# Vector-engine transpose added ahead of gate and up weight dequantisation in the setup block

A Trainium2 kernel in raw Bass, reviewed for correctness before it was run.

## The reference

~~~python
import numpy as np
import jax
import jax.numpy as jnp
def _softmax(x, axis=-1):
    return jax.nn.softmax(x, axis=axis)
def _gelu(x):
    return jax.nn.gelu(x, approximate=True)
def _silu(x):
    return jax.nn.silu(x)
def _sigmoid(x):
    return jax.nn.sigmoid(x)
def _layernorm(x, axis=-1, eps=1e-05):
    m = jnp.mean(x, axis=axis, keepdims=True)
    v = jnp.var(x, axis=axis, keepdims=True)
    return (x - m) / jnp.sqrt(v + eps)
def _scatter_add(tgt, idx, src, axis=0):
    return tgt.at[idx].add(src)
def _segment_sum(src, seg, n):
    return jax.ops.segment_sum(src, seg, n)
kernel_name = 'mk_macaron_d1_jaxref_r8_30e8dd'
def setup_inputs(seed: int=0):
    np.random.seed(seed)
    _w = jnp.asarray
    def _L0_attn_setup():
        import jax, jax.numpy as jnp
        import numpy as np
        B, T, D = (4, 256, 128)
        NUM_HEADS, HEAD_DIM = (16, 64)
        ROPE_THETA = 10000.0
        def precompute_freqs_cis(dim, max_seq_len, theta=10000.0):
            inv_freq = 1.0 / theta ** (jnp.arange(0, dim, 2, dtype=jnp.float32) / dim)
            freqs = jnp.outer(jnp.arange(max_seq_len, dtype=jnp.float32), inv_freq)
            return (jnp.cos(freqs), jnp.sin(freqs))
        def apply_rotary_emb(x, cos, sin):
            c = cos[None, None, :, :]
            s = sin[None, None, :, :]
            x1, x2 = jnp.split(x.astype(jnp.float32), 2, axis=-1)
            return jnp.concatenate([x1 * c - x2 * s, x1 * s + x2 * c], axis=-1).astype(x.dtype)
        key = jax.random.key(seed)
        ks = jax.random.split(key, 5)
        scale = 1.0 / np.sqrt(D)
        return {'x': jax.random.normal(ks[0], (B, T, D), dtype=jnp.float32), 'wq': jax.random.normal(ks[1], (NUM_HEADS * HEAD_DIM, D), dtype=jnp.float32) * scale, 'wk': jax.random.normal(ks[2], (NUM_HEADS * HEAD_DIM, D), dtype=jnp.float32) * scale, 'wv': jax.random.normal(ks[3], (NUM_HEADS * HEAD_DIM, D), dtype=jnp.float32) * scale, 'wo': jax.random.normal(ks[4], (D, NUM_HEADS * HEAD_DIM), dtype=jnp.float32) * scale}
    _L0_attn_in = _L0_attn_setup()
    def _L0_ffn_setup():
        import jax, jax.numpy as jnp
        import numpy as np
        DIM = 128
        HIDDEN = 384
        SCALE = 1.0 / 127.0
        def _dequant(w_int, dtype):
            return w_int.astype(dtype) * jnp.asarray(SCALE, dtype)
        key = jax.random.key(seed)
        k_x, k_g, k_u, k_d = jax.random.split(key, 4)
        x = jax.random.normal(k_x, (4, 256, DIM), dtype=jnp.float32)
        w_gate = jax.random.randint(k_g, (HIDDEN, DIM), -127, 128, dtype=jnp.int32)
        w_up = jax.random.randint(k_u, (HIDDEN, DIM), -127, 128, dtype=jnp.int32)
        w_down = jax.random.randint(k_d, (DIM, HIDDEN), -127, 128, dtype=jnp.int32)
        return {'x': x, 'w_gate': w_gate, 'w_up': w_up, 'w_down': w_down}
    _L0_ffn_in = _L0_ffn_setup()
    _d = {'L0_attn_x': _L0_attn_in['x'], 'L0_attn_wq': _L0_attn_in['wq'], 'L0_attn_wk': _L0_attn_in['wk'], 'L0_attn_wv': _L0_attn_in['wv'], 'L0_attn_wo': _L0_attn_in['wo'], 'L0_ffn_w_gate': _L0_ffn_in['w_gate'], 'L0_ffn_w_up': _L0_ffn_in['w_up'], 'L0_ffn_w_down': _L0_ffn_in['w_down']}
    _x0 = _d['L0_attn_x']
    _d['L0_attn_x'] = jax.random.normal(jax.random.fold_in(jax.random.key(seed), 1), (4, 1024, 128), dtype=_x0.dtype)
    del _x0
    return _d
def reference(L0_attn_x, L0_attn_wq, L0_attn_wk, L0_attn_wv, L0_attn_wo, L0_ffn_w_gate, L0_ffn_w_up, L0_ffn_w_down):
    def _L0_attn_ref(x, wq, wk, wv, wo):
        import jax, jax.numpy as jnp
        import numpy as np
        B, T, D = (4, 256, 128)
        NUM_HEADS, HEAD_DIM = (16, 64)
        ROPE_THETA = 10000.0
        def precompute_freqs_cis(dim, max_seq_len, theta=10000.0):
            inv_freq = 1.0 / theta ** (jnp.arange(0, dim, 2, dtype=jnp.float32) / dim)
            freqs = jnp.outer(jnp.arange(max_seq_len, dtype=jnp.float32), inv_freq)
            return (jnp.cos(freqs), jnp.sin(freqs))
        def apply_rotary_emb(x, cos, sin):
            c = cos[None, None, :, :]
            s = sin[None, None, :, :]
            x1, x2 = jnp.split(x.astype(jnp.float32), 2, axis=-1)
            return jnp.concatenate([x1 * c - x2 * s, x1 * s + x2 * c], axis=-1).astype(x.dtype)
        batch, seq_len, _ = x.shape
        q = jnp.einsum('btd,od->bto', x, wq, preferred_element_type=jnp.float32)
        k = jnp.einsum('btd,od->bto', x, wk, preferred_element_type=jnp.float32)
        v = jnp.einsum('btd,od->bto', x, wv, preferred_element_type=jnp.float32)
        q = q.reshape(batch, seq_len, NUM_HEADS, HEAD_DIM).transpose(0, 2, 1, 3)
        k = k.reshape(batch, seq_len, NUM_HEADS, HEAD_DIM).transpose(0, 2, 1, 3)
        v = v.reshape(batch, seq_len, NUM_HEADS, HEAD_DIM).transpose(0, 2, 1, 3)
        cos, sin = precompute_freqs_cis(HEAD_DIM, seq_len, ROPE_THETA)
        q = apply_rotary_emb(q, cos, sin)
        k = apply_rotary_emb(k, cos, sin)
        scale = jnp.asarray(HEAD_DIM ** (-0.5), dtype=jnp.float32)
        scores = jnp.einsum('bhid,bhjd->bhij', q, k, preferred_element_type=jnp.float32) * scale
        causal = jnp.tril(jnp.ones((seq_len, seq_len), dtype=bool))
        scores = jnp.where(causal, scores, -jnp.inf)
        probs = jax.nn.softmax(scores, axis=-1).astype(x.dtype)
        out = jnp.einsum('bhij,bhjd->bhid', probs, v, preferred_element_type=jnp.float32).astype(x.dtype)
        out = out.transpose(0, 2, 1, 3).reshape(batch, seq_len, NUM_HEADS * HEAD_DIM)
        out = jnp.einsum('btd,od->bto', out, wo, preferred_element_type=jnp.float32)
        return out
    def _L0_ffn_ref(x, w_gate, w_up, w_down):
        import jax, jax.numpy as jnp
        import numpy as np
        DIM = 128
        HIDDEN = 384
        SCALE = 1.0 / 127.0
        def _dequant(w_int, dtype):
            return w_int.astype(dtype) * jnp.asarray(SCALE, dtype)
        wg = _dequant(w_gate, x.dtype)
        wu = _dequant(w_up, x.dtype)
        wd = _dequant(w_down, x.dtype)
        gate = jnp.einsum('bsd,hd->bsh', x, wg)
        up = jnp.einsum('bsd,hd->bsh', x, wu)
        h = jax.nn.silu(gate) * up
        return jnp.einsum('bsh,dh->bsd', h, wd)
    x = L0_attn_x
    x = x + 0.5 * _L0_ffn_ref(_layernorm(x, axis=-1), L0_ffn_w_gate, L0_ffn_w_up, L0_ffn_w_down)
    x = x + _L0_attn_ref(_layernorm(x, axis=-1), L0_attn_wq, L0_attn_wk, L0_attn_wv, L0_attn_wo)
    x = x + 0.5 * _L0_ffn_ref(_layernorm(x, axis=-1), L0_ffn_w_gate, L0_ffn_w_up, L0_ffn_w_down)
    return x
_drawn_inputs = setup_inputs
def setup_inputs(seed=0):
    import zlib
    import numpy as np
    out = dict(_drawn_inputs(seed))
    spreads = {}
    factors = {'L0_attn_wq': 8.0, 'L0_attn_wk': 8.0, 'L0_attn_wv': 8.0, 'L0_attn_wo': 8.0}
    for name, (base, spread) in spreads.items():
        noise = np.random.default_rng([zlib.crc32(name.encode()), seed]).standard_normal(out[name].shape)
        drawn = base * np.exp(spread * noise) if base else spread * noise
        out[name] = jnp.asarray(drawn.astype(out[name].dtype))
    for name, factor in factors.items():
        out[name] = (out[name] * factor).astype(out[name].dtype)
    return out
~~~

## The kernel before

This version passed the check below.

Parts that the change does not touch are left out, as marked.

~~~python
import concourse.bass as bass
from concourse import mybir
from collections import namedtuple
from contextlib import ExitStack
F32 = mybir.dt.float32
F32R = mybir.dt.float32r
INT32 = mybir.dt.int32
ACT = mybir.ActivationFunctionType
ALU = mybir.AluOpType
AX = mybir.AxisListType
BATCH, SEQ, DIM = 4, 1024, 128
HEADS, HEAD_DIM, HIDDEN = 16, 64, 384
TOKENS = BATCH * SEQ
ROPE_THETA = 10000.0
EPS = 1e-5
DEQUANT = 1.0 / 127.0
SCORE_SCALE = HEAD_DIM ** -0.5
P = 128
CHUNK = 512
N_CHUNKS = TOKENS // CHUNK
FF_TILES = HIDDEN // P
PAIRS = HEADS // 2
ALL_PAIRS = BATCH * PAIRS
BLOCKS = SEQ // P
HALF = HEAD_DIM // 2
MASKED = 1e30
EXP_AND_LN = "natural_log_exp_and_others"
# ... lines 28 to 32 left out
def some(count):
    return not isinstance(count, int) or count > 0
def settle(engine):
    engine.nop(nofuse=True)
def for_each(engine, count, body):
# ... lines 38 to 118 left out
def macaron_half(nc, tag, x, x_rest_arrived, weights, mean_of, eps_col, mem_a, mem_b, banks, xn_out,
                 x_out, stored, ahead, o, early):
    (gate_high, gate_low), (up_high, up_low), w_down = weights
    with ExitStack() as ctx:
        def sem(name):
            return ctx.enter_context(nc.semaphore(f"{tag}_{name}"))
        def sb(name, shape, dt=F32):
            return ctx.enter_context(nc.sbuf_tensor(f"{tag}_{name}", shape, dt))
# ... lines 127 to 147 left out
        FIRST_V = (0, 1, 3, 2)
        K = FF_TILES
        PAIRS_OF_CHUNKS = N_CHUNKS // 2
# ... lines 151 to 160 left out
        with nc.Block() as block:
# ... lines 162 to 323 left out
            def xn_parts_of_b(engine, unit, c, u, last_sent):
# ... lines 325 to 327 left out
                if some(last_sent):
                    engine.wait_ge(stored[u], last_sent)
                settle(engine)
                unit.tensor_copy(xn_b_parts[u][:, 0, :], xn_b[u]).then_inc(xn_b_high_done, 1)
                engine.wait_ge(xn_b_high_done, c + 1)
# ... lines 333 to 408 left out
            if norm_b:
                @block.gpsimd
                def _(pool):
                    def body(i):
                        for u in range(2):
                            c = 2 * i + u
                            pool.wait_ge(low_done, c + 5)
                            settle(pool)
                            xn_parts_of_b(pool, nc.gpsimd, c, u, 16 * i)
                    def last_body(i):
                        for u in range(2):
                            xn_parts_of_b(pool, nc.gpsimd, 2 * i + u, u, 16 * i)
                            if u == 0:
                                pool.wait_ge(o.high_done, 1)
                                settle(pool)
                                low_half(nc.gpsimd, o, 0)
                    pool.wait_ge(low_done, 2)
# ... lines 426 to 486 left out
def attention(nc, x, last_xn, xn_dram, xn_stored, inv_dram, wo_pairs, ahead_of, o, constants,
# ... lines 488 to 492 left out
    with ctx:
        def sb(name, shape, dt=F32):
            return ctx.enter_context(nc.sbuf_tensor(name, shape, dt))
        def sem(name):
            return ctx.enter_context(nc.semaphore(name))
# ... lines 498 to 504 left out
        TILES = [(0, 1, 6, 7), (2, 3, 4, 5)]
        OFFSET = [[P * sum(b + 1 for b in tiles[:r]) for r in range(4)] for tiles in TILES]
        WIDTH = P * sum(b + 1 for b in TILES[0])
        UNITS = [(h, r) for h in range(2) for r in (3, 2, 1, 0)]
        NU = 2 * len(UNITS)
        KEYS = [tiles[3] + 1 for tiles in TILES]
        NK = sum(KEYS)
        TURNS = [[(0, (0,)), (0, (1,)), (1, (0,)), (1, (1,))] + [(j, (0, 1)) for j in range(2, 8)],
                 [(j, (h,)) for j in range(4) for h in range(2)] + [(4, (0, 1)), (5, (0, 1))]]
        RING = [[0, 1, 2, 3, 4, 5, 7, 9, 10, 11], [12, 13, 14, 15, 16, 17, 18, 19, 21, 23]]
        RING_SUM, RING_OUT = [6, 20], [22, 8]
        NR = 24
        N_QK, N_LOW = 16 * 8, 16 * 2
# ... lines 518 to 533 left out
        AHEAD_UNITS = [(0, n) for n in range(6)] + [(None, n) for n in range(4)] + [(1, n) for n in range(6)]
# ... lines 535 to 738 left out
        def _(act):
# ... lines 740 to 746 left out
            def exponential(p, g, k):
                h, r = UNITS[k]
                col = slice(4 * h + r, 4 * h + r + 1)
                act.wait_ge(scores_taken, unit(p, g, k))
                settle(act)
                own = part_of_probs(g, k)
                nc.scalar.activation(own, own, ACT.Exp, bias=neg_max[g][:, col], scale=-1.0,
# ... lines 754 to 837 left out
        def _(dve):
# ... lines 839 to 841 left out
            def max_of(p, g, k):
# ... lines 843 to 847 left out
                x0, x1 = scores_at(g, k)
                settle(dve)
                nc.vector.tensor_tensor_reduce(out=part_of_probs(g, k), in0=wide_banks[k % 2][:, x0:x1],
                                               in1=tri_mask[:, SEQ - (x1 - x0):], scale=1.0, scalar=3e38, op0=ALU.add,
# ... lines 852 to 945 left out
            for u in range(2):
                pair(ALL_PAIRS // 2 - 1, u, False, True)
            normalise(ALL_PAIRS - 1, 1)
            add_to_x(BATCH - 1, 1, 0, ALL_PAIRS)
        @block.gpsimd
        def _(pool):
            def rope_half(p2, u, c, ahead=False):
                done = 2 * (2 * p2 + u) + c
                pool.wait_ge(proj_free, (9, 16)[c] if ahead else proj_unit(p2, u, 3 * c + 2))
                pool.wait_ge(low_done, done)
                settle(pool)
                sum_half(nc.gpsimd, o)
                pool.wait_ge(sum_done, done + 1)
                if c == 0:
                    for half in range(2):
                        pool.wait_ge(filled_qk[1 - u][half], N_QK * (p2 + u))
                    pool.wait_ge(filled_low[1 - u], N_LOW * (p2 + u))
                settle(pool)
                cols = slice(c * CHUNK, (c + 1) * CHUNK)
                nc.gpsimd.tensor_copy(o.parts[:, 0, :, cols], o.rotated[:]).then_inc(high_done, 1)
                pool.wait_ge(high_done, done + 1)
                settle(pool)
                low_half(nc.gpsimd, o, c)
            def pair(i, u):
                for c in range(2):
                    rope_half(i + 1, u, c)
            for h in range(2):
                nc.gpsimd.memset(k_low[1][h][HEAD_DIM:P, :].bitcast(F32), 0.0).then_inc(zeros_done, 1)
            pool.wait_ge(zeros_done, 4)
            for c in range(2):
                rope_half(0, 1, c, ahead=True)
            for u in range(2):
                pair(0, u)
            with pool.Fori(1, ALL_PAIRS // 2 - 1) as i:
                for u in range(2):
                    pair(i, u)
        @block.sync
        def _(sp):
            def load_qk(w_index):
                sp.dma_start(w_qk[:].bitcast(F32), w_split[w_index][:, :, 0:256]).then_inc(qk_loaded, 16)
            def load_v(w_index):
                sp.dma_start(w_v[:].bitcast(F32), w_split[w_index][:, :, 256:512]).then_inc(v_loaded, 16)
            def load_xn(batch):
                sp.dma_start(xn_cur[:].bitcast(F32), xn_dram[:, :, bass.ds(batch * SEQ, SEQ)]).then_inc(xn_loaded, 16)
            def load_wo(u, w_index):
                sp.dma_start(wo_cur[:, u, :], wo_pairs[w_index]).then_inc(wo_loaded[u], 16)
            def may_fill(p):
                sp.wait_ge(low_done, 2 * p + 2)
                settle(sp)
                sp.wait_ge(scores_full, NU * (p - 1))
            def copy_v(p, quad, u):
                if some(p):
                    sp.wait_ge(proj_free, v_unit(quad, 3))
                    settle(sp)
                    if some(NK * (p - 1)):
                        sp.wait_ge(out_step, NK * (p - 1))
                sp.dma_start(v_cur[:, u, :, :], v_stage[:, :, u * P:(u + 1) * P]).then_inc(v_copied[u], 16)
            def send_inv(p, g):
                at = RING_SUM[g]
                sp.wait_ge(ring_free[at % 2], bank_count(p, at))
                sp.dma_start(inv_dram[g], inv_rows[g][:]).then_inc(inv_sent[g], 16)
            def spread_inv(p, g):
                sp.wait_ge(inv_sent[g], 16 * (p + 1))
                if some(p):
                    settle(sp)
                    sp.wait_ge(head_done, 2 * p + g - 1)
                for h in range(2):
                    sp.dma_start(inv_sum[g][HEAD_DIM * h:HEAD_DIM * (h + 1), :].rearrange("d (r q) -> d r q", r=4),
                                 inv_dram[g].rearrange("(h r) q -> h r q", h=2)[h:h + 1].to_broadcast([HEAD_DIM, 4, P])
                                 ).then_inc(inv_spread[g], 16)
            def pair(i, u, first, last):
                p = 2 * i + u
                has_next = not (last and u == 1)
                if has_next and not (first and u == 0):
                    may_fill(p + 1)
                    for c in range(2):
                        for h in range(2):
                            fill_qk(sp, o, 1 - u, c, h)
                send_inv(p, 0)
                if has_next and not (first and u == 0):
                    for h in range(2):
                        fill_low(sp, o, 1 - u, h)
                spread_inv(p, 0)
                if has_next:
                    copy_v(p + 1, i + u, 1 - u)
                    if not (first and u == 0):
                        sp.wait_ge(ring_full, ring_count(p, RING_OUT[1]))
                    load_wo(1 - u, (2 * i + u + 1) % PAIRS)
                    if not (last or (last is None and u == 1)):
                        sp.wait_ge(proj_full, proj_unit(i + 1, u, 5))
                        load_qk((2 * i + u + 3) % PAIRS)
                    if u == 1 and not (last or last is None):
                        load_v((2 * i + 4) % PAIRS)
                        load_xn((2 * i + 4) // PAIRS)
                send_inv(p, 1)
                spread_inv(p, 1)
            copy_v(0, 0, 0)
            load_wo(0, 0)
            for u in range(2):
                sp.dma_start(xn_dram[:, :, (N_CHUNKS - 2 + u) * CHUNK:(N_CHUNKS - 1 + u) * CHUNK],
                             last_xn[u]).then_inc(xn_stored[u], 16)
            sp.wait_ge(proj_full, ahead_unit(1, 5))
            load_qk(2)
            load_v(2)
            for c in range(2):
                sp.wait_ge(low_done, 2 + c + 1)
                for h in range(2):
                    fill_qk(sp, o, 1, c, h)
            for h in range(2):
                fill_low(sp, o, 1, h)
            for u in range(2):
                sp.wait_ge(xn_stored[u], 16 * N_CHUNKS // 2)
            for u in range(2):
                pair(0, u, True, False)
            with sp.Fori(1, ALL_PAIRS // 2 - 2) as i:
                for u in range(2):
                    pair(i, u, False, False)
            for u in range(2):
                pair(ALL_PAIRS // 2 - 2, u, False, None)
            for u in range(2):
                pair(ALL_PAIRS // 2 - 1, u, False, True)
def macaron(nc, x_t, w_gate_t, w_up_t, w_down_t, w_qkv, wo_pairs, cos_d, sin_d, y_t):
    xn_dram = nc.dram_tensor("xn_scratch", [P, 2, TOKENS], F32, kind="Internal").ap()
    inv_dram = [nc.dram_tensor(f"inv_scratch{g}", [8, P], F32, kind="Internal").ap() for g in range(2)]
    w_split = nc.dram_tensor("w_scratch", [PAIRS, P, 2, 512], F32, kind="Internal").ap()
    ctx = ExitStack()
    with ctx:
        def sb(name, shape, dt=F32):
            return ctx.enter_context(nc.sbuf_tensor(name, shape, dt))
        x = sb("x", [P, TOKENS])
        shared_a = sb("shared_a", [P, TOKENS])
        shared_b = sb("shared_b", [P, BLOCKS * 256])
        cos, sin = sb("cos", [P, SEQ]), sb("sin", [P, SEQ])
        split_weights = [[sb(f"w_{n}_{part}", [P, HIDDEN], F32R) for part in ("high", "low")] for n in ("gate", "up")]
        w_down = sb("w_down", [P, FF_TILES, DIM])
        mean_of, eps_col = sb("mean_of", [P, P]), sb("eps_col", [P, 1])
        tri_mask, ident = sb("tri_mask", [P, SEQ]), sb("ident", [P, P])
        xn_cur = sb("xn_cur", [P, 2, SEQ], F32R)
        w_qk = sb("w_qk", [P, 2, 256], F32R)
        w_v = sb("w_v", [P, 2, 256], F32R)
        wide_banks = [ctx.enter_context(nc.psum_tensor(f"wide{i}", [P, SEQ], F32)) for i in range(2)]
        banks = [w[:, k * CHUNK:(k + 1) * CHUNK] for w in wide_banks for k in range(2)]
        banks += [ctx.enter_context(nc.psum_tensor(f"bank{i}", [P, CHUNK], F32))[:] for i in range(4, 8)]
        def sem(name):
            return ctx.enter_context(nc.semaphore(name))
        x_arrived = [sem(f"x_arrived{c}") for c in range(2)]
        x_rest_arrived, tables_arrived = sem("x_rest_arrived"), sem("tables_arrived")
        w_arrived, qk_loaded, v_loaded, xn_loaded = (sem(n) for n in ("w_arrived", "qk_loaded", "v_loaded", "xn_loaded"))
        terms, cross, rotated = (sb(n, [P, 2, CHUNK]) for n in ("terms", "cross", "rotated"))
        k_hh, q_hl, k_low = ([[sb(f"{n}0{h}", [P, SEQ], F32R) for h in range(2)]] for n in ("k_hh", "q_hl", "k_low"))
        o = Operands(sb("parts", [P, 2, 2, SEQ], F32R), terms, cross, rotated, k_hh, q_hl, k_low, sem("proj_full"),
                     sem("proj_free"), sem("sum_done"), sem("high_done"), sem("low_done"), sem("zeros_done"),
                     [[sem(f"filled_qk{u}{c}") for c in range(2)] for u in range(2)],
                     [sem(f"filled_low{u}") for u in range(2)], cos, sin, tables_arrived)
        first_half = ctx.enter_context(ExitStack())
        w_plain = first_half.enter_context(nc.sbuf_tensor("w_plain", [P, PAIRS, 512], F32))
        ahead = Ahead(w_plain, w_arrived, w_split, w_qk, w_v, xn_cur, qk_loaded, v_loaded, xn_loaded)
        xn_stored, x_stored = ([sem(f"{n}_stored{u}") for u in range(2)] for n in ("xn", "x"))
        mem_a = shared_a[:].rearrange("p (t n) -> p t n", n=CHUNK)
        mem_b = shared_b[:].rearrange("p (t n) -> p t n", n=CHUNK)
        v_stage = shared_b[:].rearrange("p (b d) -> p b d", d=256)
        def early_sems(tag):
            return [sem(f"{tag}_{n}") for n in ("mean_full", "centred_done", "square_done", "var_full", "ln_done",
                                                "rstd_done", "xn_done", "high_done", "low_done")]
        centred1, rstd = (first_half.enter_context(nc.sbuf_tensor(n, [P, CHUNK], F32)) for n in ("centred_a1", "rstd_a"))
        xn_high, xn_low = ([first_half.enter_context(nc.sbuf_tensor(f"{n}{u}", [P, CHUNK], F32R))[:] for u in range(2)]
                           for n in ("xn_high", "xn_low"))
        early_first = Early(*early_sems("first"), [mem_b[:, 0, :], centred1[:]], mem_b[:, 1, :], mem_b[:, 3, :], rstd[:],
                            xn_high, xn_low, mean_of[:], eps_col[:, 0:1], 1)
        early_second = Early(*early_sems("second"), [mem_b[:, 0, :], terms[:, 0, :]], mem_b[:, 1, :], mem_b[:, 3, :],
                             terms[:, 1, :], [xn_cur[:, 0, c * CHUNK:(c + 1) * CHUNK] for c in range(2)],
                             [xn_cur[:, 1, c * CHUNK:(c + 1) * CHUNK] for c in range(2)], mean_of[:], eps_col[:, 0:1], 2)
        with ExitStack() as setup:
            w_int = [setup.enter_context(nc.sbuf_tensor(f"w_int{n}", [P, HIDDEN], INT32)) for n in range(3)]
            w_float = [setup.enter_context(nc.sbuf_tensor(f"w_float{n}", [P, HIDDEN], F32)) for n in range(2)]
            arrived = [setup.enter_context(nc.semaphore(f"w_arrived{n}")) for n in range(3)]
            constants = setup.enter_context(nc.semaphore("constants"))
            dequantised, high_done, low_done = (setup.enter_context(nc.semaphore(n)) for n in (
                "dequantised", "w_high_done", "w_low_done"))
            with nc.Block() as block:
                @block.sync
                def _(sp):
                    for c in range(2):
                        sp.dma_start(x[:, c * CHUNK:(c + 1) * CHUNK], x_t[:, c * CHUNK:(c + 1) * CHUNK]).then_inc(x_arrived[c], 16)
                    for n, w in enumerate((w_gate_t, w_up_t, w_down_t)):
                        sp.dma_start(w_int[n][:], w).then_inc(arrived[n], 16)
                    sp.dma_start(x[:, 2 * CHUNK:], x_t[:, 2 * CHUNK:]).then_inc(x_rest_arrived, 16)
                    for n in range(PAIRS // 2):
                        pairs = slice(2 * n, 2 * n + 2)
                        sp.dma_start(w_plain[:, pairs, :], w_qkv[:, pairs, :]).then_inc(w_arrived, 16)
                    sp.dma_start(cos[:], cos_d).then_inc(tables_arrived, 16)
                    sp.dma_start(sin[:], sin_d).then_inc(tables_arrived, 16)
                @block.vector
                def _(dve):
                    nc.vector.memset(mean_of[:], 1.0 / DIM).then_inc(constants, 1)
                    nc.vector.memset(eps_col[:], EPS).then_inc(constants, 1)
                    nc.vector.memset(tri_mask[:], 0.0).then_inc(constants, 1)
                    nc.vector.memset(ident[:], 1.0).then_inc(constants, 1)
                    def split_weights_of(n):
                        dve.wait_ge(arrived[n], 16)
                        nc.vector.tensor_scalar(w_float[n][:], w_int[n][:], DEQUANT, None, ALU.mult).then_inc(dequantised, 1)
                        dve.wait_ge(dequantised, n + 1)
                        high, low = split_weights[n]
                        nc.vector.tensor_copy(high[:], w_float[n][:]).then_inc(high_done, 1)
                        dve.wait_ge(high_done, n + 1)
                        nc.vector.tensor_tensor(low[:], w_float[n][:], high[:].bitcast(F32), ALU.subtract).then_inc(low_done, 1)
                    for c in range(2):
                        dve.wait_ge(x_arrived[c], 16)
                        early_centre(nc, dve, early_first, c, x, (banks[5], banks[7])[c])
                        split_weights_of(c)
                    early_normalise(nc, dve, early_first, 0)
                    dve.wait_ge(arrived[2], 16)
                    nc.vector.tensor_scalar(w_down[:].rearrange("p k d -> p (k d)"), w_int[2][:], DEQUANT, None,
                                            ALU.mult).then_inc(dequantised, 1)
                    dve.wait_ge(low_done, 2)
                    dve.wait_ge(dequantised, 3)
                @block.tensor
                def _(pe):
                    pe.wait_ge(constants, 1)
                    for c in range(2):
                        pe.wait_ge(x_arrived[c], 16)
                        early_mean(nc, early_first, c, x, (banks[5], banks[7])[c])
                    for c in range(2):
                        early_variance(nc, pe, early_first, c, (banks[6], banks[4])[c])
                @block.scalar
                def _(act):
                    act.preload_act_table_set(EXP_AND_LN)
                    act.wait_ge(constants, 2)
                    for c in range(2):
                        early_square(nc, act, early_first, c)
                    for c in range(2):
                        early_rstd(nc, act, early_first, c, (banks[6], banks[4])[c])
                @block.gpsimd
                def _(pool):
                    pool.wait_ge(constants, 4)
                    nc.gpsimd.affine_select(out=ident[:], in_=ident[:], compare_op=ALU.is_equal, fill=0.0, base=0,
                                            pattern=[[1, P]], channel_multiplier=-1).then_inc(constants, 1)
                    tri = tri_mask[:, SEQ - P:]
                    nc.gpsimd.affine_select(out=tri, in_=tri, compare_op=ALU.is_ge, fill=MASKED, base=0,
                                            pattern=[[-1, P]], channel_multiplier=1).then_inc(constants, 1)
                    pool.wait_ge(constants, 6)
        weights = (*split_weights, w_down)
        macaron_half(nc, "first", x, x_rest_arrived, weights, mean_of, eps_col, mem_a, mem_b, banks, xn_dram, None,
                     xn_stored, ahead, o, early_first)
        first_half.close()
        last_xn = [mem_a[:, u:u + 2, :] for u in (4, 6)]
        attention(nc, x, last_xn, xn_dram, xn_stored, inv_dram, wo_pairs, ahead, o,
                  (tri_mask, ident), shared_a, v_stage, wide_banks, banks[4:8], early_second)
        macaron_half(nc, "second", x, None, weights, mean_of, eps_col, mem_a, mem_b, banks, None, y_t,
                     x_stored, None, None, early_second)
def kernel(L0_attn_x, L0_attn_wq, L0_attn_wk, L0_attn_wv, L0_attn_wo, L0_ffn_w_gate, L0_ffn_w_up, L0_ffn_w_down):
    import numpy as np
    import concourse.bacc as bacc
    from concourse.bass_utils import run_bass_kernel_spmd
    def per_pair(w, heads):
        return np.asarray(w).reshape(-1, heads * HEAD_DIM, DIM).transpose(0, 2, 1)
    wq, wk = (np.asarray(w).reshape(PAIRS, 2, 2, HALF, DIM) for w in (L0_attn_wq, L0_attn_wk))
    wqk = np.stack([wq, wk], axis=1).transpose(0, 5, 3, 1, 2, 4).reshape(PAIRS, DIM, 4 * HEAD_DIM)
    wv = np.repeat(per_pair(L0_attn_wv, 4), 2, axis=0)
    w_down = np.asarray(L0_ffn_w_down).T.reshape(FF_TILES, P, DIM).transpose(1, 0, 2).reshape(P, HIDDEN)
    inv_freq = (np.float32(1.0) / np.float32(ROPE_THETA) ** (np.arange(0, HEAD_DIM, 2, dtype=np.float32) / np.float32(HEAD_DIM)))
    angles = np.outer(inv_freq, np.arange(SEQ, dtype=np.float32)).astype(np.float32)
    c, s = np.cos(angles).astype(np.float32), np.sin(angles).astype(np.float32)
    to_q = np.float32(-SCORE_SCALE)
    arrays = {
        "x_t": np.ascontiguousarray(np.asarray(L0_attn_x).reshape(TOKENS, DIM).T),
        "w_gate_t": np.ascontiguousarray(np.asarray(L0_ffn_w_gate).T),
        "w_up_t": np.ascontiguousarray(np.asarray(L0_ffn_w_up).T),
        "w_down_t": np.ascontiguousarray(w_down),
        "w_qkv": np.ascontiguousarray(np.concatenate([wqk, wv], axis=2).transpose(1, 0, 2)),
        "wo_pairs": np.ascontiguousarray(np.asarray(L0_attn_wo).T.reshape(PAIRS, P, DIM)),
        "cos_d": np.ascontiguousarray(np.concatenate([c * to_q, c * to_q, c, c])),
        "sin_d": np.ascontiguousarray(np.concatenate([s * to_q, s * to_q, s, s])),
    }
    nc = bacc.Bacc("TRN2", target_bir_lowering=False, num_devices=1, dynamic_dma_scratch_size=1024)
    args = [nc.dram_tensor(n, a.shape, mybir.dt.from_np(a.dtype), kind="ExternalInput").ap() for n, a in arrays.items()]
    y_t = nc.dram_tensor("y_t", [P, TOKENS], F32, kind="ExternalOutput").ap()
    macaron(nc, *args, y_t)
    r = run_bass_kernel_spmd(nc, [arrays], core_ids=[0])
    return np.asarray(r.results[0]["y_t"]).T.reshape(BATCH, SEQ, DIM)
~~~

## The change

The setup block now runs the Vector engine's 32x32-block transpose over each integer gate and up weight tile as it arrives, with the integers viewed as fp32 so that both operands have one dtype. The result goes to the float staging tile. The existing dequantising multiply then refills that tile from the same integers, so the high and low weight parts and everything after them should keep their values while the extra instruction takes its place in the stream.

~~~diff
--- before.py
+++ after.py
@@ -1142,8 +1142,10 @@
                     nc.vector.memset(tri_mask[:], 0.0).then_inc(constants, 1)
                     nc.vector.memset(ident[:], 1.0).then_inc(constants, 1)
                     def split_weights_of(n):
                         dve.wait_ge(arrived[n], 16)
+                        nc.vector.transpose(w_float[n][:], w_int[n][:].bitcast(F32))
+                        settle(dve)
                         nc.vector.tensor_scalar(w_float[n][:], w_int[n][:], DEQUANT, None, ALU.mult).then_inc(dequantised, 1)
                         dve.wait_ge(dequantised, n + 1)
                         high, low = split_weights[n]
                         nc.vector.tensor_copy(high[:], w_float[n][:]).then_inc(high_done, 1)
~~~

## The check

The check is the build for the chip, then a run in the instruction-level simulator with its race detector on. The run must end, and the outputs must be finite and agree with the reference within bounds. The ways it can end:

A. it passes
B. a data race: two accesses to the same memory (SBUF, PSUM or DRAM) that nothing orders, a PSUM bank conflict among them
C. a semaphore race: a wait that different increments can meet, or an increment or clear that is not ordered with a wait and can change what the wait sees
D. deadlock or hang: instructions wait on each other for ever, whether the build finds the cycle, the simulator stops, or the run times out
E. NaN or inf turns up in an output or on the way
F. wrong values: finite, but they differ from the reference by more than the check allows
G. a read of memory that was never written or still holds another tile's data, or an access out of bounds
H. the build refuses the kernel: no space, an operand or instruction that the hardware rules do not allow, or a check of the builder such as low-precision accumulation
I. the chip stops the program with an error

## The review, before the run

**What is touched.** `split_weights_of(n)` runs for n = 0 and 1. Each call now issues `nc.vector.transpose(w_float[n][:], w_int[n][:].bitcast(F32))`, then `settle(dve)`, then the old `tensor_scalar` into the same `w_float[n]`. The transposed data is never consumed: `tensor_scalar` reads `w_int[n]` and overwrites all 384 columns.

**Arrival of the input.** `dve.wait_ge(arrived[n], 16)` precedes the transpose. Each `arrived[n]` belongs to one DMA, so 16 means that `w_int[n]` has landed. This is not an uninitialised read. Both later accesses to `w_int[n]` are reads.

**Values seen as fp32.** The weights come from `randint(..., -127, 128)`, so 127 of 255 values are negative. As int32, -1 is 0xFFFFFFFF and -127 is 0xFFFFFF81. Viewed as fp32, every such word has an all-ones exponent and a nonzero mantissa, which is NaN. About 24,500 of the 49,152 words in each tile are therefore NaN. The positive words are subnormals.

The transpose reads these as an fp32 operand and writes them to an fp32 tile. A simulator that requires finite intermediates stops here, at n = 0, before `tensor_scalar` runs. If transpose is treated as pure bit movement, the NaNs vanish under the overwrite.

**Write after write on `w_float[n]`.** The transpose carries no `then_inc`, and no wait separates it from `tensor_scalar`. `settle(dve)` is `engine.nop(nofuse=True)`. The Trainium skill's PSUM page says that the sequencer waits only for earlier instructions to be dispatched when it runs a nop, not for them to complete. So the nop proves nothing about the transpose's writes.

The two instructions write the same 1,536 bytes per partition. The rest of the function waits on a semaphore after each producer whose result it reads, for example `dve.wait_ge(dequantised, n + 1)`. The Pool code likewise waits on its own `low_done` before reusing `rotated`.

In-order completion on one engine may make this harmless in value: the `constants` waits at 1 and 2 already rely on in-order increments. A race detector that wants a semaphore between same-engine accesses would still report it, when `tensor_scalar` issues.

**Semaphore counts.** The transpose increments nothing. `dequantised` still reaches 1, 2 and 3, and `high_done` and `low_done` still reach 2. The closing waits `dve.wait_ge(low_done, 2)` and `dve.wait_ge(dequantised, 3)` still hold. No new wait exists, so there is no deadlock. The Tensor and Scalar engines merely see Vector results such as `early_centre` for c = 1 arrive later.

**Shape and dtype.** Both operands are [128, 384] with 4-byte elements, and both dimensions are multiples of 32. The bitcast gives input and output one dtype. The Trainium skill's VectorE page states that this transpose works on 32x32 blocks only, so the tile is permuted per block. That does not matter because the result is overwritten. A builder refusal of a 4-byte transpose is possible but unlikely.

**Memory and lifetime.** No buffer is added. `w_float` and `w_int` stay allocated until the setup block ends. PSUM is untouched by the new lines. One SBUF input cannot create the two-quadrant Vector hazard.

**Numerics.** If both writes land in order, `w_float[n]` holds `w_int * DEQUANT` as before. The high and low parts are bit-identical to the passing version, and wrong final values are improbable.

**Least trusted place.** The transpose line itself: it feeds negative integers as fp32 NaNs into a float tile, and its write is unordered against the next instruction. The NaN appears when the transpose executes. The overlap exists only once the second write is reached, so the NaN is the likelier first report.

A 0.14, B 0.34, C 0.01, D 0.01, E 0.40, F 0.02, G 0.02, H 0.05, I 0.01

Forecast: E

## The result

The version produced NaN or inf.

~~~text
NonfiniteError: w_int0 has 24337 nan elements, 49.51375325520833%
~~~

## The repair

A later version passed the same check. Against the failing version:

~~~diff
--- before.py
+++ after.py
@@ -1133,24 +1133,25 @@
                     for n in range(PAIRS // 2):
                         pairs = slice(2 * n, 2 * n + 2)
                         sp.dma_start(w_plain[:, pairs, :], w_qkv[:, pairs, :]).then_inc(w_arrived, 16)
                     sp.dma_start(cos[:], cos_d).then_inc(tables_arrived, 16)
                     sp.dma_start(sin[:], sin_d).then_inc(tables_arrived, 16)
                 @block.vector
                 def _(dve):
                     nc.vector.memset(mean_of[:], 1.0 / DIM).then_inc(constants, 1)
                     nc.vector.memset(eps_col[:], EPS).then_inc(constants, 1)
+                    dve.wait_ge(constants, 2)
+                    nc.vector.transpose(tri_mask[:, 0:128], mean_of[:]).then_inc(constants, 1)
+                    dve.wait_ge(constants, 3)
                     nc.vector.memset(tri_mask[:], 0.0).then_inc(constants, 1)
                     nc.vector.memset(ident[:], 1.0).then_inc(constants, 1)
                     def split_weights_of(n):
                         dve.wait_ge(arrived[n], 16)
-                        nc.vector.transpose(w_float[n][:], w_int[n][:].bitcast(F32))
-                        settle(dve)
                         nc.vector.tensor_scalar(w_float[n][:], w_int[n][:], DEQUANT, None, ALU.mult).then_inc(dequantised, 1)
                         dve.wait_ge(dequantised, n + 1)
                         high, low = split_weights[n]
                         nc.vector.tensor_copy(high[:], w_float[n][:]).then_inc(high_done, 1)
                         dve.wait_ge(high_done, n + 1)
                         nc.vector.tensor_tensor(low[:], w_float[n][:], high[:].bitcast(F32), ALU.subtract).then_inc(low_done, 1)
                     for c in range(2):
                         dve.wait_ge(x_arrived[c], 16)
                         early_centre(nc, dve, early_first, c, x, (banks[5], banks[7])[c])
@@ -1173,25 +1174,25 @@
                 def _(act):
                     act.preload_act_table_set(EXP_AND_LN)
                     act.wait_ge(constants, 2)
                     for c in range(2):
                         early_square(nc, act, early_first, c)
                     for c in range(2):
                         early_rstd(nc, act, early_first, c, (banks[6], banks[4])[c])
                 @block.gpsimd
                 def _(pool):
-                    pool.wait_ge(constants, 4)
+                    pool.wait_ge(constants, 5)
                     nc.gpsimd.affine_select(out=ident[:], in_=ident[:], compare_op=ALU.is_equal, fill=0.0, base=0,
                                             pattern=[[1, P]], channel_multiplier=-1).then_inc(constants, 1)
                     tri = tri_mask[:, SEQ - P:]
                     nc.gpsimd.affine_select(out=tri, in_=tri, compare_op=ALU.is_ge, fill=MASKED, base=0,
                                             pattern=[[-1, P]], channel_multiplier=1).then_inc(constants, 1)
-                    pool.wait_ge(constants, 6)
+                    pool.wait_ge(constants, 7)
         weights = (*split_weights, w_down)
         macaron_half(nc, "first", x, x_rest_arrived, weights, mean_of, eps_col, mem_a, mem_b, banks, xn_dram, None,
                      xn_stored, ahead, o, early_first)
         first_half.close()
         last_xn = [mem_a[:, u:u + 2, :] for u in (4, 6)]
         attention(nc, x, last_xn, xn_dram, xn_stored, inv_dram, wo_pairs, ahead, o,
                   (tri_mask, ident), shared_a, v_stage, wide_banks, banks[4:8], early_second)
         macaron_half(nc, "second", x, None, weights, mean_of, eps_col, mem_a, mem_b, banks, None, y_t,
                      x_stored, None, None, early_second)
~~~

## Which parts matter

Each of these was run through the same check:

- only the part of the repair at lines 1142 to 1142 (from `nc.vector.memset(tri_mask[:], 0.0).then_inc(constants, 1)`) of the failing version: failed with a data race ("RaceCondition: Single-core race (core 0) / READ(ident) without proper synchronization with prior op WRITE(ident) which is DVE instruction #5, but this READ is only synchronized with DVE instructions through #4. / Prior Instruction I-72 : DVE Memset out=[dt.float32@ident_set:[[128, 128], [1, 128]]] mode=Const constant=1065353216  update:S[constants]++1")
- only the part of the repair at lines 1146 to 1147 (from `nc.vector.transpose(w_float[n][:], w_int[n][:].bitcast(F32))`) of the failing version: passed the check
- only the part of the repair at lines 1182 to 1182 (from `pool.wait_ge(constants, 4)`) of the failing version: produced NaN or inf, as before
- only the part of the repair at lines 1188 to 1188 (from `pool.wait_ge(constants, 6)`) of the failing version: produced NaN or inf, as before

## Why

**The line.** The fault is `nc.vector.transpose(w_float[n][:], w_int[n][:].bitcast(F32))`. `w_int[n]` is an `INT32` tile filled by DMA with signed weights, and the bitcast makes the instruction read those bits as fp32.

**The arithmetic.** The reference draws weights from -127 to 127. In int32, -1 is 0xFFFFFFFF and -127 is 0xFFFFFF81. Read as fp32, each negative weight has every exponent bit set and a nonzero mantissa, which is NaN. Zero reads as zero, and 1 to 127 read as subnormals, which are finite.

A tile has 128 x 384 = 49,152 words. Negatives are 127 of 255 values, so about 24,479 NaNs are expected. The tool counted 24,337, and 24,337 / 49,152 is 49.5138 percent, the printed figure. The NaN count is thus close to what the negative weights alone would give.

**The order of events.** In its first pass the loop over `c` calls `split_weights_of(0)`, after `early_centre`. After `dve.wait_ge(arrived[n], 16)` with n = 0 the gate weights are in place, and the transpose reads them as fp32. The message names `w_int0`, the input of that first call, not `w_float0`. The data itself is sound. `tensor_scalar` reads the same bytes as `INT32`, and the version before the change passed with that read.

The transposed result is never used, because `tensor_scalar` refills the whole of `w_float[n]`. The failure is therefore a NaN on the way, not a wrong weight.

**What removes it.** The part at lines 1146 to 1147 deletes the transpose and its `settle(dve)`. Alone it passed the check. It cures the fault rather than silencing it: no instruction there reads the integers as fp32 any more, and dequantisation keeps its one integer read. The result is the version before the change, as printed.

**What has nothing to do with it.** The other parts put a transpose of a finite tile, `mean_of`, elsewhere and adjust the count of `constants` for it.

- The part at line 1142 alone gave a data race. It adds a third increment, so `ident`'s memset becomes the fifth, while Pool still has `pool.wait_ge(constants, 4)`. The tool says exactly that: the read is synchronised through instruction #4, and the write is #5.
- The part at line 1182 alone still gave NaN or inf. By the code it would also leave Pool waiting for 5 when only 4 increments come before it. The run did not report that.
- The part at line 1188 alone still gave NaN or inf. By the code its wait for 7 would see only 6. That too was not reported.

So the two waits are raised only because of the new transpose of `mean_of`.

**Not settled.** The failing transpose had no increment, and only a nop stood between it and `tensor_scalar`, which writes the same tile. No run above reports a race there, and the runs that kept the transpose each ended on another fault. Whether the detector would object is not known. A version that keeps this transpose but gives it finite data, or orders it with a semaphore, was not run.

## On a chip

The NaN bits themselves would do no harm if the two writes land in order, since the code overwrites all of `w_float[n]` from the integers before anything reads it; so as to the NaN only the checker is seen to object. That rests on the code, not on a run on a chip. Whether the transpose's write is safely ahead of `tensor_scalar`'s on a chip, with only a nop between them, is not shown.

## The review in hindsight

The forecast was right, and the deciding step was reading the data rather than only the shapes: "As int32, -1" style bit patterns were worked out for the drawn range, giving "About 24,500 of the 49,152 words in each tile are therefore NaN". The tool counted 24,337. The review also placed the stop "at n = 0, before `tensor_scalar` runs", which agrees with the message naming `w_int0`.

It gave the data race a chance of 0.34 because the transpose has no increment and `settle(dve)` is a nop. It then ordered the two correctly: the NaN exists when the transpose executes, while the overlap needs the second write. The runs do not settle whether that race would have been reported.

One small point: it left open that a transpose might count as pure bit movement. The message shows that the check looked at the fp32 view of the input itself, so a dead result gave no protection.

## What to carry to other kernels

When an integer tile is bitcast to a float dtype to satisfy an instruction, work out the bit patterns of the values it really holds: small negative int32 values are fp32 NaNs. A finiteness check can object to the operand at the read, so it does not help that the result is overwritten and never used. When an increment is added in front of others on a shared semaphore, recheck every wait on that semaphore and raise those whose count is meant to cover an increment after the new one, as the race on `ident` showed.
